# A change to a kernel

A Trainium2 kernel in raw Bass. Each change is traced through the code before it is run; then its result is given, and at the end why.

## The inputs

From the reference program:

~~~python
kernel_name = 'mk_xattn_seq_d4_seqx_r8_57d083'
~~~

The reference program's inputs, by name, type and shape:

~~~text
x: float32 [4, 256, 256]
ctx_2048: float32 [4, 256, 256]
mask_BxS2_bf1: bool [4, 256]
mask_Bx1xSxS2_ff0: float32 [4, 1, 256, 256]
L0_xattn_ln1_scale: float32 [256]
L0_xattn_ln1_offset: float32 [256]
L0_xattn_wq1: float32 [256, 2048]
L0_xattn_bq1: float32 [2048]
L0_xattn_wk1: float32 [256, 2048]
L0_xattn_bk1: float32 [2048]
L0_xattn_wv1: float32 [256, 2048]
L0_xattn_bv1: float32 [2048]
L0_xattn_wo1: float32 [2048, 256]
L0_xattn_bo1: float32 [256]
L0_xattn_bias_k1: float32 [1, 1, 16, 128]
L0_xattn_bias_v1: float32 [1, 1, 16, 128]
L0_xattn_ln2_scale: float32 [256]
L0_xattn_ln2_offset: float32 [256]
L0_xattn_wq2: float32 [256, 2048]
L0_xattn_bq2: float32 [2048]
L0_xattn_wk2: float32 [256, 2048]
L0_xattn_bk2: float32 [2048]
L0_xattn_wv2: float32 [256, 2048]
L0_xattn_bv2: float32 [2048]
L0_xattn_wo2: float32 [2048, 256]
L0_xattn_bo2: float32 [256]
L0_xattn_bias_k2: float32 [1, 1, 16, 128]
L0_xattn_bias_v2: float32 [1, 1, 16, 128]
L0_xattn_ln_mlp_scale: float32 [256]
L0_xattn_ln_mlp_offset: float32 [256]
L0_xattn_w_fc1: float32 [256, 1024]
L0_xattn_b_fc1: float32 [1024]
L0_xattn_w_fc2: float32 [1024, 256]
L0_xattn_b_fc2: float32 [256]
L1_xattn_ln1_w: float32 [256]
L1_xattn_ln1_b: float32 [256]
L1_xattn_ln2_w: float32 [256]
L1_xattn_ln2_b: float32 [256]
L1_xattn_maa_x: float32 [256]
L1_xattn_maa_w1: float32 [256, 160]
L1_xattn_maa_w2: float32 [5, 32, 256]
L1_xattn_maa_stack: float32 [5, 256]
L1_xattn_time_decay: float32 [256]
L1_xattn_decay_w1: float32 [256, 64]
L1_xattn_decay_w2: float32 [64, 256]
L1_xattn_faaaa: float32 [32, 8]
L1_xattn_Wr: float32 [256, 256]
L1_xattn_Wk: float32 [256, 256]
L1_xattn_Wv: float32 [256, 256]
L1_xattn_Wg: float32 [256, 256]
L1_xattn_Wo: float32 [256, 256]
L1_xattn_gn_w: float32 [256]
L1_xattn_gn_b: float32 [256]
L1_xattn_ffn_maa_k: float32 [256]
L1_xattn_ffn_maa_r: float32 [256]
L1_xattn_ffn_Wk: float32 [256, 256]
L1_xattn_ffn_Wr: float32 [256, 256]
L1_xattn_ffn_Wv: float32 [256, 256]
L2_xattn_Wq: float32 [256, 256]
L2_xattn_Wk: float32 [256, 256]
L2_xattn_Wv: float32 [256, 256]
L2_xattn_Wo: float32 [256, 256]
L2_xattn_ln_gamma: float32 [256]
L2_xattn_ln_beta: float32 [256]
L2_xattn_gate: float32 [1]
L3_xattn_Wq: float32 [256, 256]
L3_xattn_bq: float32 [256]
L3_xattn_Wk: float32 [256, 64]
L3_xattn_bk: float32 [64]
L3_xattn_Wv: float32 [256, 64]
L3_xattn_bv: float32 [64]
L3_xattn_Wo: float32 [256, 256]
L3_xattn_bo: float32 [256]
L3_xattn_gamma: float32 [256]
L3_xattn_beta: float32 [256]
~~~

## The kernel

This version passes the check below. Parts that the changes do not touch are left out, as marked.

~~~python
from contextlib import ExitStack
import numpy as np
import concourse.bass as bass
from concourse import mybir
F32 = mybir.dt.float32
F32R = mybir.dt.float32r
U8 = mybir.dt.uint8
ALU = mybir.AluOpType
ACT = mybir.ActivationFunctionType
AX = mybir.AxisListType
P = 128
B, S, D = 4, 256, 256
TOK = B * S
NT = TOK // P
NC = D // P
# ... lines 16 to 34 left out
class Chip:
    def __init__(self, nc, stack):
        self.nc = nc
        def sb(name, shape, dt=F32):
            return stack.enter_context(nc.sbuf_tensor(name, shape, dt))
# ... lines 40 to 46 left out
        self.psum = stack.enter_context(nc.psum_tensor("psum", [P, 8, BANK], F32))
        self.semaphores = []
    def semaphore(self, name):
# ... lines 50 to 56 left out
    def vec(self, name, c, i=0):
        r = VROWS[name] + i
        return self.vecs[:, c, r:r + 1]
def tiles_of(dram):
    return dram.rearrange("b (u p) d -> p (b u) d", p=P)
class LayerNorm:
    def __init__(self, chip, stack, tag, rows, scale_of, offset_of, eps, hi=None, lo=None, plain=None, bank=0, room=None):
        sb = lambda n, s: stack.enter_context(chip.nc.sbuf_tensor(f"{tag}_{n}", s, F32))
        self.tag, self.chip, self.rows, self.scale_of, self.offset_of, self.eps = tag, chip, rows, scale_of, offset_of, float(eps)
        self.hi, self.lo, self.plain, self.bank, self.ready = hi, lo, plain, bank, None
        self.xn, self.full = room if room else (sb("normed", [P, NT, D]), sb("full", [P, 4, BANK]) if hi is not None else None)
        self.bn, self.mv, self.ve, self.rstd = sb("bn", [P, NT, 6]), sb("mean_var", [P, NT, 2]), sb("var_eps", [P, NT]), sb("rstd", [P, NT])
        self.stats, self.aggr, self.var_ok, self.rstd_ok, self.normed, self.turned, self.full_ok, self.hi_ok, self.turned_out = (
            chip.semaphore(f"{tag}_{n}") for n in ("stats", "aggr", "var_ok", "rstd_ok", "normed", "turned", "full_ok", "hi_ok", "turned_out"))
    def piece(self, t, n):
        return t[:, n % 2, (n // 2) * HALF:(n // 2 + 1) * HALF]
    def gpsimd(self, pool):
        for h in range(2):
            four = slice(4 * h, 4 * h + 4)
            pool.wait_ge(self.var_ok, h + 1)
            pool.tensor_tensor(self.rstd[:, four], self.ve[:, four], self.chip.expo[:, four], ALU.pow).then_inc(self.rstd_ok, 1)
        if self.hi is not None:
            for n in (0, 2):
                pool.wait_ge(self.hi_ok, n + 1)
                pool.tensor_tensor(self.piece(self.lo, n), self.full[:, n, :], self.piece(self.hi, n).bitcast(F32), ALU.subtract)
    def statistics(self, dve, h):
        if self.ready:
            dve.wait_ge(self.ready[0], self.ready[1] + 2 * h + 2)
        for j in range(4 * h, 4 * h + 4):
            dve.bn_stats(self.bn[:, j, :], self.rows[:, j, :]).then_inc(self.stats, 1)
        for j in range(4 * h, 4 * h + 4):
            dve.wait_ge(self.stats, j + 1)
            dve.bn_aggr(self.mv[:, j, :], self.bn[:, j, :]).then_inc(self.aggr, 1)
        dve.wait_ge(self.aggr, 4 * h + 4)
        dve.tensor_scalar(self.ve[:, 4 * h:4 * h + 4], self.mv[:, 4 * h:4 * h + 4, 1], self.eps, None, ALU.add).then_inc(self.var_ok, 1)
    def normalise(self, dve, h):
        dve.wait_ge(self.rstd_ok, h + 1)
        for j in range(4 * h, 4 * h + 4):
            dve.tensor_scalar(self.xn[:, j, :], self.rows[:, j, :], self.mv[:, j, 0:1], self.rstd[:, j:j + 1], ALU.subtract, ALU.mult).then_inc(self.normed, 1)
# ... lines 96 to 102 left out
    def tensor(self, pe):
        for n in range(4):
            half, c = n // 2, n % 2
            pe.wait_ge(self.normed, half * 4 + 4)
            for t in range(4):
                mm = pe.transpose(self.chip.psum[:, self.bank + n, t * P:(t + 1) * P], self.xn[:, half * 4 + t, c * P:(c + 1) * P], self.chip.ident[:, :])
            mm.then_inc(self.turned, 1)
    def scalar(self, act):
        for n in range(4):
            half, c = n // 2, n % 2
            src = self.chip.psum[:, self.bank + n, :]
            act.wait_ge(self.turned, n + 1)
            if self.hi is not None:
                act.activation(self.full[:, n, :], src, ACT.Identity, scale=self.scale_of(c), bias=self.offset_of(c)).then_inc(self.full_ok, 1)
            else:
                act.activation(self.plain(c, half), src.rearrange("p (b s) -> p b s", b=2), ACT.Identity, scale=self.scale_of(c), bias=self.offset_of(c)).then_inc(self.turned_out, 1)
def run_layernorm(chip, ln, prefetch=None, turns=(), vector_then=None, scalar_then=None):
    ps = chip.psum
    t_full, t_read = chip.semaphore(f"{ln.tag}_also_turned"), chip.semaphore(f"{ln.tag}_also_read")
    jobs = [(rows, out, n) for rows, out in turns for n in range(4)]
    bank = lambda k: ps[:, (4 + k) % 8, :]
    with chip.nc.Block() as block:
        if prefetch:
            block.sync(prefetch)
        block.gpsimd(ln.gpsimd)
        @block.tensor
        def _(pe):
            for k, (rows, _out, n) in enumerate(jobs):
                for t in range(4):
                    mm = pe.transpose(bank(k)[:, t * P:(t + 1) * P], rows[:, (n % 2) * 4 + t, (n // 2) * P:(n // 2 + 1) * P], chip.ident[:, :])
                mm.then_inc(t_full, 1)
            if jobs:
                pe.wait_ge(t_read, len(jobs))
            ln.tensor(pe)
        @block.scalar
        def _(act):
            for k, (_rows, out, n) in enumerate(jobs):
                act.wait_ge(t_full, k + 1)
                act.activation(out[:, n // 2, (n % 2) * HALF:(n % 2 + 1) * HALF], bank(k), ACT.Copy).then_inc(t_read, 1)
            ln.scalar(act)
            if scalar_then:
                scalar_then(act)
        @block.vector
        def _(dve):
            ln.statistics(dve, 0)
            ln.statistics(dve, 1)
            ln.normalise(dve, 0)
            ln.normalise(dve, 1)
            ln.cut(dve)
            if vector_then:
                vector_then(dve)
QUAD = 4
NQ = H0 // QUAD
HB = B // 2
HT = HALF // P
# ... lines 158 to 189 left out
def stage_layer0(chip, d, raw, prefetch):
    nc, ps = chip.nc, chip.psum
# ... lines 192 to 205 left out
    with ExitStack() as st:
        sb = lambda n, s, t=F32: st.enter_context(nc.sbuf_tensor(f"a_{n}", s, t))
        sem = lambda n: chip.semaphore(f"a_{n}")
# ... lines 209 to 220 left out
        one = sb("ones", [P, 2])
# ... lines 222 to 227 left out
        bn, mv, ve, rstd = sb("ln_bn", [P, HT, 6]), sb("ln_mean_var", [P, HT, 2]), sb("ln_var_eps", [P, HT]), sb("ln_rstd", [P, HT])
# ... lines 229 to 251 left out
        two = lambda ap: ap.rearrange("p (b s) -> p b s", b=HB)
        def later(order, what, steps):
# ... lines 254 to 264 left out
        with nc.Block() as block:
            @block.sync
            def _(sp):
                def weights(n, j):
# ... lines 269 to 281 left out
                    dst = raw[n][:, :, :]
                    if j == LOOPS and n == 'v':
                        dst = dst.rearrange("p c (f n) -> p (c f) n", n=D)
# ... lines 285 to 385 left out
            def _(pe):
# ... lines 387 to 403 left out
                for i in range(-1, LOOPS + 1):
                    for s in ORDER[i]:
# ... lines 406 to 410 left out
                        if k == 'C':
                            half = i + 1
# ... lines 413 to 514 left out
            def _(act):
# ... lines 516 to 524 left out
                for i in range(-1, LOOPS + 1):
                    for s in act_order(ORDER[i]):
                        k, m = s[0], int(s[1])
                        n = USE.get((i, s))
                        if k == 'E':
# ... lines 530 to 533 left out
                            for q in range(2):
                                act.activation(prob[:, m % 4, q, 0:S + 1], s_bank(g)[:, q, 0:S + 1], ACT.Exp,
                                               bias=negm[:, m % 4, q:q + 1], accum_out=tot[:, m % 4, q:q + 1]).then_inc(s_exp, 1)
# ... lines 537 to 574 left out
            def _(dve):
# ... lines 576 to 612 left out
                for i in range(-1, LOOPS + 1):
                    e = event_of(i)
                    t0 = e % 2 * HT
                    for s in dve_order(ORDER[i]):
# ... lines 617 to 665 left out
                        elif k in 'QK':
# ... lines 667 to 671 left out
                            else:
                                dve.scalar_tensor_tensor(k_lo[:, m, :, 0:S], two(acc(n)), hv(att_of(i + 1), 1)[:, hh:hh + 1], k_hi[:, m, :, 0:S].bitcast(F32),
                                                         ALU.add, ALU.subtract).then_inc(acc_free, 1)
                                if m == QUAD - 1:
                                    key_columns(i + 1)
                        elif k == 'V':
                            dve.wait_ge(acc_hi, HI[i, s] + 1)
                            dve.tensor_tensor(v_lo[:, m, :], acc(n), v_hi[:, m, :].bitcast(F32), ALU.subtract).then_inc(acc_free, 1)
                        elif k == 'A':
                            hh = head(i, m)
                            dve.wait_ge(acc_hi, HI[i, s] + 1)
                            dve.scalar_tensor_tensor(c_lo[:, m, :], acc(n), hv(att_of(i), 4)[:, hh:hh + 1], c_hi[:, m, :].bitcast(F32),
                                                     ALU.add, ALU.subtract).then_inc(acc_free, 1)
# ... lines 685 to 687 left out
                        elif k == 'B':
# ... lines 689 to 697 left out
                            dve.tensor_tensor(bvo[0:H0, a, :], bvo[0:H0, a, :], acc(n)[0:H0, 0:D], ALU.add).then_inc(acc_free, 1)
                        elif k == 'O':
                            rows = slice(half_of(i - 1) * HT + 2 * m, half_of(i - 1) * HT + 2 * m + 2)
                            dve.wait_ge(acc_full, n + 1)
                            dve.tensor_tensor(chip.x[:, rows, :], chip.x[:, rows, :], acc(n).rearrange("p (j n) -> p j n", j=2), ALU.add).then_inc(acc_free, 1)
                        elif k == 'F':
                            j = m + (8 if i == LOOPS else 0)
                            dst = [u_of(a, c, m) for a, c in ((q_hi, k_hi), (q_lo, k_lo))]
                            dve.wait_ge(acc_hi, HI[i, s] + 1)
                            dve.tensor_copy(dst[0], two(u[:, j % UB, :])).then_inc(acc_free, 1)
                            dve.wait_ge(acc_free, n + 1)
                            dve.tensor_tensor(dst[1], two(u[:, j % UB, :]), dst[0].bitcast(F32), ALU.subtract).then_inc(u_ok, 1)
                        elif k == 'G':
                            half = m // 2
                            rows = slice(half * HT + 2 * (m % 2), half * HT + 2 * (m % 2) + 2)
                            dve.wait_ge(acc_full, n + 1)
                            dve.wait_ge(b2_ok, half + 1)
                            dve.tensor_tensor(chip.x[:, rows, :], chip.x[:, rows, :], acc(n).rearrange("p (j n) -> p j n", j=2), ALU.add).then_inc(acc_free, 1)
E1 = 256
H1, S1 = 32, 8
KM = 32
NMIX = 5
KD = 64
L1_WEIGHTS = ['Wr', 'Wk', 'Wv', 'Wg', 'Wo', 'ffn_Wk', 'ffn_Wr', 'ffn_Wv']
R1 = S + 1
def layer1_memory(chip, st, d, raw):
    nc = chip.nc
    sb = lambda n, s: st.enter_context(nc.sbuf_tensor(f"r_{n}", s, F32))
    place = [raw[n][:, :, i * E1:(i + 1) * E1] for n in 'qkv' for i in range(2)] + [raw['o'][:, 2 * i:2 * i + 2, :] for i in range(2)]
    w = dict(zip(L1_WEIGHTS, place))
    m = {'w': w, 'maa_w1': sb("maa_w1", [P, NC, NMIX * KM]), 'maa_w2': sb("maa_w2", [P, E1]), 'maa_w2e': sb("maa_w2e", [KM, E1]),
         'decay_w1': sb("decay_w1", [P, NC, KD]), 'decay_w2': sb("decay_w2", [KD, E1]),
         's0': sb("s0", [P, NC, B, S1]), 'ld': chip.semaphore("ld_layer1")}
    ld = m['ld']
    count = [0]
    def load(sp):
        def go(dst, src):
            sp.dma_start(dst, src).then_inc(ld, 16)
            count[0] += 16
        for b in range(B):
            go(m['s0'][:, :, b, :], d['ctx_2048'][b, 2:2 + S1, :].rearrange("r (q e) -> (r q) e", e=S1).rearrange("(c p) e -> p c e", p=P))
        go(m['maa_w1'][:, :, :], d['L1_xattn_maa_w1'].rearrange("(c p) n -> p c n", p=P))
        go(m['maa_w2'][:, :], d['L1_xattn_maa_w2'][0:4].rearrange("i k n -> (i k) n"))
        go(m['maa_w2e'][:, :], d['L1_xattn_maa_w2'][4])
        go(m['decay_w1'][:, :, :], d['L1_xattn_decay_w1'].rearrange("(c p) n -> p c n", p=P))
        go(m['decay_w2'][:, :], d['L1_xattn_decay_w2'])
        for n in L1_WEIGHTS:
# ... lines 745 to 751 stand in the diff
    with ExitStack() as st:
        sb = lambda n, s, t=F32: st.enter_context(nc.sbuf_tensor(f"mix_{n}", s, t))
        sem = lambda n: chip.semaphore(f"mix_{n}")
        sx = sb("shift", [P, NC, B, S])
        first = sb("first", [P, NC, B, S])
        lowA, lowB = sb("lowA", [P, TOK]), sb("lowB", [KM, TOK])
        scaled = sb("scaled", [P, 2, NC, TOK])
        mixed = sb("mixed", [P, 3, NC, TOK])
        e1 = sb("e1", [P, 2, BANK])
        th = sb("th", [P, 2, BANK])
        same = sb("same_head", [P, P])
        dmask = sb("d_mask", [P, S1])
        spread = sb("spread", [P, S1, P], F32R)
        gather = sb("gather", [P, S1, P])
# ... lines 766 to 772 stand in the diff
        ruk, ru = first, mixed[:, 0]
        z = [mixed[:, 2], sx[:, :, :, :].rearrange("p c b s -> p c (b s)")]
        att, sq = scaled[:, 0], scaled[:, 1]
        dec = flat(first[0:KD, 0, :, :])
# ... lines 777 to 785 stand in the diff
        issue = [key for u in uses if u[0] not in turn.values() for key in [u[:2]] + ([(turn[u[0]], u[1])] if u[0] in turn else [])]
        made = {key: i + 1 for i, key in enumerate(issue)}
        nth = lambda i: sum(u[2] == uses[i][2] for u in uses[:i + 1])
        last_read = lambda i: made[('d1', 1) if ORDER[i - 3] == 'w' else ('p' + ORDER[i - 3], 3)]
# ... lines 790 to 804 stand in the diff
        bh = lambda n: slice(2 * (n % 2), 2 * (n % 2) + 2)
        kv_of = lambda c: ps[:, 2 * c:2 * c + 2, :].rearrange("p h n -> p (h n)")
        cm_first, cm_shifted, cm_mixed, k_full, relu_ok, kk_ok, r_full, tanh_ok, o2_full, t_ok = (
            chip.semaphore(f"cm_{n}") for n in ("first", "shifted", "mixed", "k_full", "relu_ok", "kk_ok", "r_full", "tanh_ok", "v_full", "t_ok"))
        sx2, xr = wT, first
        xk = rT[:, :, :].rearrange("p c (b s) -> p c b s", s=S)
        kk = state[:, 0].rearrange("p c b s -> p c (b s)")
        tanh_r = state[:, 1].rearrange("p c b s -> p (c b s)").rearrange("p (t n) -> p t n", n=D)
        gated_v = scaled[:, 0].rearrange("p c n -> p (c n)").rearrange("p (t n) -> p t n", n=D)
        two = lambda q: slice(2 * q, 2 * q + 2)
        def channel_mix_vector(dve):
            def mix(dst, name, h):
                for c in range(NC):
                    dve.wait_ge(cm_shifted, 2 * h + c + 1)
                    dve.scalar_tensor_tensor(dst[:, c, two(h), :], sx2[:, c, two(h), :], chip.vec(name, c), xe[:, c, two(h), 1:R1], ALU.mult, ALU.add).then_inc(cm_mixed, 1)
            def square(c, h):
                dve.wait_ge(relu_ok, 2 * h + c + 1)
                n = 2 * c + h
                dve.scalar_tensor_tensor(kk[:, c, half(n)], ps[:, n, :], 0.0, kk[:, c, half(n)], ALU.max, ALU.mult).then_inc(kk_ok, 1)
            dve.wait_ge(cm_first, 1)
            for h in range(2):
                dve.wait_ge(ln.turned_out, 2 * h + 2)
                for c in range(NC):
                    dve.tensor_tensor(sx2[:, c, two(h), :], xe[:, c, two(h), 0:S], xe[:, c, two(h), 1:R1], ALU.subtract).then_inc(cm_shifted, 1)
# ... lines 829 to 835 left out
            for q in range(4):
                dve.wait_ge(o2_full, q + 1)
                dve.wait_ge(tanh_ok, q + 1)
                dve.scalar_tensor_tensor(gated_v[:, two(q), :], tanh_r[:, two(q), :], 1.0, ps[:, 2 * (q % 2) + q // 2, :].rearrange("p (j n) -> p j n", j=2), ALU.add, ALU.mult).then_inc(t_ok, 1)
                dve.wait_ge(t_ok, q + 1)
                dve.scalar_tensor_tensor(chip.x[:, two(q), :], gated_v[:, two(q), :], 0.5, chip.x[:, two(q), :], ALU.mult, ALU.add)
        def channel_mix_scalar(act):
            for h in range(2):
                for c in range(NC):
                    n = 2 * c + h
                    act.wait_ge(k_full, 2 * h + c + 1)
                    act.activation(kk[:, c, half(n)], ps[:, n, :], ACT.Relu).then_inc(relu_ok, 1)
                for q in (2 * h, 2 * h + 1):
                    act.wait_ge(r_full, q + 1)
                    act.activation(tanh_r[:, two(q), :], ps[:, 4 + q, :].rearrange("p (j n) -> p j n", j=2), ACT.Tanh, scale=0.5).then_inc(tanh_ok, 1)
        def channel_mix_tensor(pe):
            for h in range(2):
                pe.wait_ge(cm_mixed, 4 * h + 2)
                for c in range(NC):
                    n = 2 * c + h
                    for k in range(NC):
                        mm = pe.matmul(ps[:, n, :], w['ffn_Wk'][:, k, c * P:(c + 1) * P], flat(xk[:, k, two(h), :]), start=k == 0, stop=k == NC - 1)
                    mm.then_inc(k_full, 1)
                pe.wait_ge(cm_mixed, 4 * h + 4)
                pe.wait_ge(ln.turned_out, 4)
                for t in range(4 * h, 4 * h + 4):
                    for k in range(NC):
                        mm = pe.matmul(ps[:, 4 + t // 2, (t % 2) * D:(t % 2 + 1) * D], xr[:, k, t // 2, (t % 2) * P:(t % 2 + 1) * P], w['ffn_Wr'][:, k, :], start=k == 0, stop=k == NC - 1)
                    if t % 2:
                        mm.then_inc(r_full, 1)
            for t in range(NT):
                q = t // 2
                if t % 4 == 0:
                    pe.wait_ge(kk_ok, 2 * (t // 4) + 2)
                for k in range(NC):
                    mm = pe.matmul(ps[:, 2 * (q % 2) + q // 2, (t % 2) * D:(t % 2 + 1) * D], kk[:, k, t * P:(t + 1) * P], w['ffn_Wv'][:, k, :], start=k == 0, stop=k == NC - 1)
# ... lines 872 to 877 stand in the diff
                    n, bank = num[key], bank_of(key)
                    prior = [i for i in range(n) if bank_of(uses[i][:2]) == bank]
                    if prior:
                        pe.wait_ge(act_free if uses[prior[-1]][2] == 'act' else dve_free, nth(prior[-1]))
                    return ps[:, bank, :]
                def product(key, weight, cols, src, rows=P):
                    out = begin(key)[0:rows, :]
                    for c in range(NC):
                        mm = pe.matmul(out, weight[:, c, cols], src(c), start=c == 0, stop=c == NC - 1)
                    mm.then_inc(full, 1)
                def spread_values(e, c):
                    if c == 0:
# ... lines 890 to 904 stand in the diff
                    if key == ('pg', 0):
# ... lines 906 to 918 stand in the diff
                        else:
                            lhs, rhs = m['maa_w2e'][:, c * P:(c + 1) * P], lowB[:, half(n)]
                        tile = (KM * i, 0) if i < 4 else (0, 0)
                        pe.matmul(out, lhs, rhs, start=True, stop=True, tile_position=tile).then_inc(full, 1)
                    elif what == 'd1':
                        if n == 0:
                            pe.wait_ge(mix_dve, 1)
                            pe.wait_ge(mix_pool, 1)
                        product(key, m['decay_w1'], slice(0, KD), lambda c: mixed[:, 0, c, half(n)], KD)
                    elif what == 'd2':
                        pe.wait_ge(dec_ok, 2)
                        out = begin(key)
                        pe.matmul(out, m['decay_w2'][:, (n // 2) * P:(n // 2 + 1) * P], dec[:, half(n)], start=True, stop=True).then_inc(full, 1)
                    else:
# ... lines 933 to 936 left out
                        product(key, w['W' + what[1]], slice((n // 2) * P, (n // 2 + 1) * P), lambda c: mixed[:, i % 3, c, half(n)])
                def gather_outputs(g, cs):
                    for c in cs:
                        pe.wait_ge(z_ok, NC * g + c + 1)
                        for n in (2 * c, 2 * c + 1):
                            mm = pe.matmul(ps[:, 4 + n, :], gather[:, g, :], z[g % 2][:, c, half(n)], start=g == 0, stop=g == S1 - 1)
                            if g == S1 - 1:
                                mm.then_inc(g_full, 1)
                    if g < S1 - 1 and 1 in cs:
                        mm.then_inc(g_full, 1)
                def gather_bonus(n):
                    if n == 0:
                        pe.wait_ge(centre_ok, 1)
                    pe.wait_ge(ru_v, n // 2 + 1)
                    pe.matmul(ps[:, 4 + n, :], centre[:, :], att[:, n // 2, half(n)], start=False, stop=False)
                for e in range(2, S1):
                    spread_values(e, 0)
                    if e == S1 - 1:
                        gather_outputs(e - LATE, range(NC))
# ... lines 956 to 962 stand in the diff
                        pe.wait_ge(ru_read, 4)
                    if e < S1 - 1:
                        gather_outputs(e - LATE, range(NC))
                    if e >= 5:
                        gather_bonus(e - 5)
                gather_bonus(3)
                gather_outputs(S1 - 2, range(NC))
                gather_outputs(S1 - 1, range(NC))
                for n in range(4):
                    pe.wait_ge(sq_ok, n + 1)
                    pe.matmul(ps[:, n, :], same[:, :], sq[:, n // 2, half(n)], start=True, stop=True).then_inc(var_full, 1)
                for t in range(NT):
# ... lines 975 to 977 left out
                        if t == 0:
                            pe.wait_ge(log_ok, 4)
                    for c in range(NC):
                        mm = pe.matmul(ps[:, t // 2, (t % 2) * D:(t % 2 + 1) * D], z[0][:, c, t * P:(t + 1) * P], w['Wo'][:, c, :], start=c == 0, stop=c == NC - 1)
                    if t % 2:
                        mm.then_inc(o_full, 1)
                ln.tensor(pe)
# ... lines 985 to 997 stand in the diff
                for e in range(S1):
                    dve.tensor_scalar(spread[:, e, :], same[:, :], dmask[:, e:e + 1], None, ALU.mult).then_inc(spread_ok, 1)
                dve.scalar_tensor_tensor(centre[:, :], same[:, :], -1.0 / S1, chip.ident[:, :], ALU.mult, ALU.add).then_inc(centre_ok, 1)
                for e in range(S1):
                    dve.tensor_scalar(gather[:, e, :], same[:, :], -1.0 / S1, None, ALU.mult).then_inc(gather_low, 1)
                for e in range(S1):
                    dve.wait_ge(gather_low, e + 1)
                    dve.tensor_scalar(gather[:, e, e:P:S1], same[:, e:P:S1], 1.0 - 1.0 / S1, None, ALU.mult).then_inc(gather_ok, 1)
                def scale(i, x, n):
                    c, h = ch(n)
                    dve.wait_ge(full, made['m' + x, n])
                    dve.scalar_tensor_tensor(batches(scaled[:, i % 2, c, half(n)]), batches(ps[:, bank_of(('m' + x, n)), :]),
                                             chip.vec('L1_xattn_maa_stack', c, MIX[x]), sx[:, c, bh(n), :], ALU.add, ALU.mult).then_inc(dve_free, 1)
                def values_low(c):
                    dve.wait_ge(v_hi_ok, c + 1)
                    dve.tensor_tensor(v_lo[:, c, :, 0:R1], vT[:, c, :, :], v_hi[:, c, :, 0:R1].bitcast(F32), ALU.subtract).then_inc(v_lo_ok, 1)
                for i, x in enumerate(ORDER):
# ... lines 1015 to 1034 stand in the diff
                        dve.tensor_tensor_scan(flat(state[:, e % 2, c, :, :]), flat(wT[:, c, :, :]), kv_of(c), 0.0, ALU.mult, ALU.add).then_inc(st_ok, 1)
                        if (e, c) == LAST:
                            dve.wait_ge(g_full, S1 - 2)
# ... lines 1038 to 1048 stand in the diff
                    dve.scalar_tensor_tensor(att[:, n // 2, half(n)], ps[:, 4 + n, :], chip.vec('L1_xattn_gn_w', n // 2), sq[:, n // 2, half(n)], ALU.mult, ALU.mult).then_inc(gn_ok, 1)
# ... lines 1050 to 1055 stand in the diff
                    norm(i)
                    if i:
                        gate(i - 1)
                gate(3)
                dve.tensor_copy(xe[:, :, :, 0:1], chip.vecs[:, :, PREV:PREV + B].unsqueeze(3)).then_inc(cm_first, 1)
                for q in range(4):
                    dve.wait_ge(o_full, q + 1)
                    dve.scalar_tensor_tensor(chip.x[:, 2 * q:2 * q + 2, :], ps[:, q, :].rearrange("p (j n) -> p j n", j=2), 0.5,
                                             chip.x[:, 2 * q:2 * q + 2, :], ALU.mult, ALU.add).then_inc(x_ok, 1)
                    if q % 2:
                        ln.statistics(dve, q // 2)
                for h in range(2):
                    ln.normalise(dve, h)
                channel_mix_vector(dve)
            @block.gpsimd
            def _(pool):
# ... lines 1072 to 1078 stand in the diff
                pool.wait_ge(mats, 2)
                pool.affine_select(out=v, in_=v, compare_op=ALU.is_ge, fill=0.0, base=S1 - 1, pattern=[[S1, HP], [0, S1]], channel_multiplier=-1).then_inc(mats, 1)
                for i, x in enumerate(ORDER):
                    pool.wait_ge(dve_free, nth(num[('m' + x, 3)]))
                    if i >= 3:
                        pool.wait_ge(full, last_read(i))
                    pool.tensor_tensor(batches(mixed[:, i % 3, 1, :]), batches(scaled[:, i % 2, 1, :]), cur(1), ALU.add).then_inc(mix_pool, 1)
                pool.wait_ge(act_free, nth(num['pr', 3]))
                for e in range(S1):
                    if e >= 2:
                        pool.wait_ge(g_full, e - 1)
                    for c in range(NC):
                        if (e, c) == LAST:
                            continue
                        pool.wait_ge(st_ok, e * NC + c + 1)
                        pool.tensor_tensor(z[e % 2][:, c, :], rT[:, c, :], flat(state[:, e % 2, c, :, :]), ALU.mult).then_inc(z_ok, 1)
                    if e == 0:
# ... lines 1096 to 1101 stand in the diff
                        pool.tensor_tensor(batches(att[:, c, :]), batches(ru[:, c, :]), vT[:, c, :, 1:R1], ALU.mult).then_inc(ru_v, 1)
# ... lines 1103 to 1121 stand in the diff
                            act.wait_ge(act_free, nth(i))
                            act.sem_inc(dec_ok, 2)
                    elif what == 'd2':
                        act.activation(e1[:, n % 2, :], src, ACT.Exp, bias=chip.vec('L1_xattn_time_decay', c)).then_inc(act_free, 1)
                        act.wait_ge(act_free, nth(i))
                        act.activation(wT[:, c, bh(n), 1:S], batches(e1[:, n % 2, :])[:, :, 0:S - 1], ACT.Exp, scale=-1.0).then_inc(e_ok, 1)
                        act.wait_ge(e_ok, n + 1)
                    elif what in ('pk', 'pv'):
                        act.activation((kT if what == 'pk' else vT)[:, c, bh(n), 1:R1], batches(src), ACT.Copy).then_inc(act_free, 1)
                        if what == 'pv' and h == 1:
                            act.wait_ge(act_free, nth(i))
                            act.wait_ge(mats_zero, 3)
                            act.activation(v_hi[:, c, :, 0:R1], vT[:, c, :, :], ACT.Copy).then_inc(v_hi_ok, 1)
                    elif what == 'pr':
# ... lines 1136 to 1144 stand in the diff
                for i, n in enumerate(SEQ):
                    act.wait_ge(var_full, n + 1)
                    act.activation(sq[:, n // 2, half(n)], ps[:, n, :], ACT.Ln, scale=1.0 / S1, bias=epsc[:, :]).then_inc(log_ok, 1)
                for i, n in enumerate(SEQ):
                    act.wait_ge(log_ok, i + 1)
                    act.activation(sq[:, n // 2, half(n)], sq[:, n // 2, half(n)], ACT.Exp, scale=-0.5).then_inc(rstd_ok, 1)
                ln.scalar(act)
# ... lines 1152 to 1180 left out
def last_layers_orders():
# ... lines 1182 to 1213 left out
    bank, earlier, held, ring = {}, {}, {}, 0
# ... lines 1215 to 1267 left out
def layers_2_and_3(chip, d, out):
    nc, ps = chip.nc, chip.psum
    pe_order, act_order, dve_order, bank_of, earlier, behind = last_layers_orders()
# ... lines 1271 to 1278 left out
    with ExitStack() as st:
        sb = lambda n, s, t=F32: st.enter_context(nc.sbuf_tensor(n, s, t))
        sem = lambda n: chip.semaphore(f"t_{n}")
# ... lines 1282 to 1294 left out
        bn, mv, ve, rstd = sb("fin_bn", [P, NT, 6]), sb("fin_mean_var", [P, NT, 2]), sb("fin_var_eps", [P, NT]), sb("fin_rstd", [P, NT])
# ... lines 1296 to 1309 left out
        f_full, act_free, dve_free, hi_ok = sem("piece_full"), sem("piece_read_act"), sem("piece_read_dve"), sem("hi_ok")
        s_full, s_read, shifted, act_shifted, turned, exp_ok, a_done, kept = (
            sem(n) for n in ("scores_full", "scores_read", "shifted", "shifted_act", "turned", "exp_ok", "sums_done", "sums_kept"))
        zeroed, placed, scaled, ones, bo_ok, mask_ok, mask_steps, gate_ok, inv_ok, bias_ok = (
            sem(n) for n in ("zeroed", "placed", "scaled", "ones", "bo_ok", "mask_ok", "mask_steps", "gate_ok", "inv_ok", "bias_ok"))
        stats, aggr, var_ok, rstd_ok, y_ok, z_ok, o_ok, stored = (
            sem(f"fin_{n}") for n in ("stats", "aggr", "var_ok", "rstd_ok", "y_ok", "z_ok", "o_ok", "stored"))
        ln = LayerNorm(chip, st, "ln_ctx", chip.ctx, lambda c: chip.vec('L2_xattn_ln_gamma', c), lambda c: chip.vec('L2_xattn_ln_beta', c),
                       EPS0, room=(pT[:, 0:4, :].rearrange("p k (u n) -> p (k u) n", u=2), None))
# ... lines 1319 to 1342 left out
        with nc.Block() as block:
# ... lines 1344 to 1365 left out
            def _(pe):
# ... lines 1367 to 1380 left out
                def piece(p):
                    kind, bank = p[0], ps[:, bank_of['F', p], :]
# ... lines 1383 to 1504 left out
            def _(act):
                def evict(p):
# ... lines 1507 to 1520 left out
                    else:
                        _, l, h, c = p
                        r = P if kind == 'Q' else SMALL[l].KR
                        dst = (q_hi if kind == 'Q' else k_hi)[0:r, c, :]
# ... lines 1525 to 1564 left out
            def _(dve):
                inverses = [0]
                def evict(p):
# ... lines 1568 to 1602 left out
                    else:
                        _, l, b = p
                        two = chip.x[:, 2 * b:2 * b + 2, :]
# ... lines 1606 to 1664 left out
            def _(pool):
# ... lines 1666 to 1691 left out
                def add_bias(b):
                    r = ROWS.index('L3_xattn_bo')
                    made(pool, ('XT3', b))
                    two = chip.x[:, 2 * b:2 * b + 2, :]
                    pool.tensor_tensor(two, two, chip.rows[:, r:r + 1, :].to_broadcast([P, 2, D]), ALU.add).then_inc(bo_ok, 1)
                def extras(i):
# ... lines 1698 to 1701 left out
                    if i == 8:
                        pool.wait_ge(ld['q3'], 16)
                        pool.tensor_scalar(w3['q'][:, :, :], w3['q'][:, :, :], -SMALL[3].scale, None, ALU.mult).then_inc(scaled, 1)
                    if i == 10:
                        pool.tensor_scalar(nq[:, :].unsqueeze(2), chip.vecs[:, :, VROWS['L3_xattn_bq']:VROWS['L3_xattn_bq'] + 1], -SMALL[3].scale, None, ALU.mult).then_inc(bias_ok, 1)
                        clear(selq[3][:].rearrange("p a g j r w -> p (a g j r w)").bitcast(F32))
                    for k in range(4):
# ... lines 1709 to 1712 left out
                        if i == 40 + 3 * k:
                            pool.wait_ge(ld['mask3'], 16)
                            two = mask3[:, 2 * k:2 * k + 2, :]
                            pool.tensor_scalar(two, two, -1.0, None, ALU.mult).then_inc(mask_ok, 1)
# ... lines 1717 to 1738 left out
                for i in range(HEADS):
                    if not on_scalar(i):
                        pool.wait_ge(s_read, i + 1)
                        pool.tensor_tensor(sc[:, i % SC, :, :], sc[:, i % SC, :, :],
                                           m[:, i % SC, :].unsqueeze(2).to_broadcast([P, 2, S]), ALU.subtract).then_inc(shifted, 1)
                    extras(i)
                inverse_deviation(B - 1)
def build(nc, d, out):
    with ExitStack() as stack:
        chip = Chip(nc, stack)
        with ExitStack() as l01:
            raw = {n: l01.enter_context(nc.sbuf_tensor(f"w{n}_raw", [P, QUAD, D] if n == 'o' else [P, NC, BANK], F32)) for n in 'qkvo'}
# ... lines 1751 to 1754 left out
            def context_again(sp):
                sp.dma_start(chip.ctx[:, 0:HT, :], tiles_of(d['ctx_2048'])[:, 0:HT, :]).then_inc(ld_ctx, 16)
                sp.wait_ge(ld_ctx, 16)
            with ExitStack() as l1:
                sb = lambda n, s: l1.enter_context(nc.sbuf_tensor(n, s, F32))
                xe = sb("xn_T", [P, NC, B, R1])
                def ln_l1(i):
# ... lines 1762 to 1775 stand in the diff
_DIRECT += [f'L1_xattn_{n}' for n in ('maa_w1', 'maa_w2', 'decay_w1', 'decay_w2')]
_DIRECT += ['mask_BxS2_bf1', 'mask_Bx1xSxS2_ff0', 'L2_xattn_gate', 'L3_xattn_bk', 'L3_xattn_bv'] + [f'L3_xattn_W{n}' for n in 'qkvo']
_TURNED = [f'L1_xattn_{n}' for n in L1_WEIGHTS] + [f'L2_xattn_W{n}' for n in 'qkvo']
def kernel(**inputs):
    import numpy as _np
    import concourse.bacc as _bacc
    from concourse import mybir as _mybir
# ... lines 1783 to 1785 left out
    laid['vecs'] = _np.concatenate([_np.reshape(inputs[n], (-1, D)) for n in VECS]
                                   + [_np.reshape(inputs['ctx_2048'][:, i], (-1, D)) for i in range(2)], 0)
# ... lines 1788 to 1794 left out
    out = nc.dram_tensor("out_0_dram", (B, S, D), F32, kind="ExternalOutput").ap()
# ... lines 1796 to 1798 left out
~~~

## The check

Each version is built for the chip and then run in the instruction-level simulator with its race detector on. The run must end, and the outputs must be finite and agree with the reference within bounds. A version can fail by a data race, a semaphore race, a deadlock, NaN or inf, wrong values, a read of memory that it has not written, or a refusal by the build. The simulator fills memory that was never written with NaN and refuses most reads of bytes that still belong to an earlier tile. The race detector takes semaphore waits and drains, with what follows from them, as order. Queue order serves between TensorE's matmuls and transposes, except in the row-tile case below; on another engine it does not order a compute instruction's write after an earlier compute instruction's read, whatever the distance. It also counts as data races, when nothing orders them, two engines on one PSUM bank and 32-partition quadrant, reads included; two matmuls from different row tiles of one tiling mode into one bank and quadrant; and two Pool instructions in which different Q7 cores both read or both write the same 16 partitions, the cores being counted from each operand's start partition. A wait on an engine's compute instruction covers its earlier compute instructions. Most reads of SBUF or PSUM bytes last written under another tensor's name are refused, padding included.

## Change 1, to the kernel above

~~~diff
--- before.py
+++ after.py
@@ -745,7 +745,7 @@
             go(w[n][:, :, :], d[f'L1_xattn_{n}_T'].rearrange("(c p) n -> p c n", p=P))
         sp.wait_ge(ld, count[0])
     return m, load
-def stage_rwkv(chip, m, xe, kT, vT, rT, wT, gT, make_ln):
+def stage_layer1(chip, m, xe, kT, vT, rT, wT, gT, make_ln, prefetch):
     nc, ps = chip.nc, chip.psum
     w = m['w']
     HP = P // S1
@@ -766,7 +766,7 @@
         centre = sb("centre", [P, P])
         v_hi, v_lo = sb("v_hi", [P, NC, B, R1 + 1], F32R), sb("v_lo", [P, NC, B, R1 + 1], F32R)
         state = sb("state", [P, 2, NC, B, S])
-        epsc = sb("eps", [P, 1])
+        epsc, one = sb("eps", [P, 1]), sb("one", [P, 1])
         cur = lambda c: xe[:, c, :, 1:R1]
         flat = lambda ap: ap.rearrange("p b s -> p (b s)")
         batches = lambda ap: ap.rearrange("p (b s) -> p b s", s=S)
@@ -777,9 +777,9 @@
         tanh_of = lambda n: (th if n < 2 else e1)[:, n % 2, :]
         MIX = {'w': 1, 'k': 0, 'v': 2, 'r': 3, 'g': 4}
         ORDER = 'wkvrg'
-        BANKS = {'low': (0, 1, 2, 3), 'mw': (4, 5, 6, 7), 'mk': (0, 1, 2, 3), 'd1': (4, 5), 'mv': (6, 7, 0, 1), 'mr': (2, 3, 4, 5),
-                 'pk': (6, 7, 0, 1), 'd2': (2, 3, 4, 5), 'pv': (6, 7, 4, 5), 'mg': (6, 7, 4, 5), 'pr': (6, 7, 4, 5), 'pg': (6, 7, 4, 5)}
-        uses = [(what, n, 'dve' if what[0] == 'm' or what == 'pg' else 'act') for what in BANKS for n in range(len(BANKS[what]))]
+        BANKS = {'low': (0, 1), 'mw': (4, 5, 6, 7), 'mk': (0, 1, 2, 3), 'logate': (4, 5), 'd1': (6, 7), 'mv': (4, 5, 0, 1), 'mr': (2, 3, 6, 7),
+                 'pk': (4, 5, 0, 1), 'd2': (2, 3, 6, 7), 'mg': (0, 1, 4, 5), 'pv': (6, 7, 2, 3), 'pr': (4, 5, 6, 7), 'pg': (4, 5, 6, 7)}
+        uses = [(what, n, 'dve' if what[0] == 'm' else 'act') for what in BANKS for n in range(len(BANKS[what]))]
         num = {u[:2]: i for i, u in enumerate(uses)}
         bank_of = lambda key: BANKS[key[0]][key[1]]
         turn = {'mw': 'mk', 'mv': 'mr'}
@@ -790,15 +790,16 @@
         full, act_free, dve_free, shifted, first_ok, low_ok, mix_dve, mix_pool, dec_ok, e_ok, th_ok = (
             sem(n) for n in ("full", "act_read", "dve_read", "shifted", "first_ok", "low_ok", "mixed_dve",
                              "mixed_pool", "dec_ok", "e_ok", "th_ok"))
-        (mats, dmask_ok, spread_ok, gather_ok, gather_low, centre_ok, mats_zero, v_hi_ok, v_lo_ok, uk_ok, ruk_ok, v_full, kv_ok, s0_ok, st_ok, z_ok, g_full, ru_full, ru_v, att_ok,
+        (mats, dmask_ok, spread_ok, gather_ok, gather_low, centre_ok, ones_ok, th_more, gate_ok, mats_zero, v_hi_ok, v_lo_ok, uk_ok, ruk_ok, v_full, kv_ok, s0_ok, st_ok, z_ok, g_full, ru_full, ru_v, att_ok,
          sq_ok, var_full, log_ok, rstd_ok, gn_ok, gated, o_full, ru_read, x_ok) = (
-            sem(n) for n in ("mats", "dmask_ok", "spread_ok", "gather_ok", "gather_low", "centre_ok", "first_zero", "v_hi_ok", "v_lo_ok", "uk_ok", "ruk_ok", "v_full", "kv_ok", "s0_ok",
+            sem(n) for n in ("mats", "dmask_ok", "spread_ok", "gather_ok", "gather_low", "centre_ok", "ones_ok", "th_more", "gate_ok", "first_zero", "v_hi_ok", "v_lo_ok", "uk_ok", "ruk_ok", "v_full", "kv_ok", "s0_ok",
                              "states_ok", "z_ok", "gathered", "ru_full", "ru_v", "gn_read", "squared", "var_full",
                              "log_ok", "rstd_ok", "normed", "gated", "out_full", "ru_read", "x_ok"))
         LATE = 2
         LAST = (S1 - 1, NC - 1)
         SEQ = (0, 2, 1, 3)
-        ln = make_ln(st, bank=4, room=(mixed[:, 1].rearrange("p c (t n) -> p (c t) n", n=D), None))
+        room = (mixed[:, 1].rearrange("p c (t n) -> p (c t) n", n=D), None)
+        ln1, ln = make_ln(1)(st, bank=4, room=room), make_ln(2)(st, bank=4, room=room)
         ln.ready = (x_ok, 0)
         ch = lambda n: (n // 2, n % 2)
         half = lambda n: slice((n % 2) * HALF, (n % 2 + 1) * HALF)
@@ -872,6 +873,7 @@
                 if t % 2:
                     mm.then_inc(o2_full, 1)
         with nc.Block() as block:
+            block.sync(prefetch)
             @block.tensor
             def _(pe):
                 def begin(key):
@@ -890,15 +892,21 @@
                         pe.wait_ge(spread_ok, e + 1)
                     if e == 0:
                         pe.wait_ge(v_lo_ok, c + 1)
-                        pe.wait_ge(act_free, nth(num['d2', 1]))
+                        if c == 0:
+                            pe.wait_ge(dve_free, nth(num['mg', 1]))
+                        else:
+                            pe.wait_ge(act_free, nth(num['pv', 3]))
                     else:
                         pe.wait_ge(st_ok, (e - 1) * NC + c + 1)
                     for n in (2 * c, 2 * c + 1):
                         out = batches(ps[:, n, :])
                         pe.matmul(out, spread[:, e, :], v_hi[:, c, bh(n), 0:S], start=True, stop=False)
                         pe.matmul(out, spread[:, e, :], v_lo[:, c, bh(n), 0:S], start=False, stop=True).then_inc(v_full, 1)
+                ln1.tensor(pe)
                 for key in issue:
                     what, n = key
+                    if key == ('mw', 0):
+                        pe.wait_ge(ln1.turned_out, 4)
                     if key == ('pr', 0):
                         spread_values(0, 0)
                         spread_values(0, 1)
@@ -906,13 +914,16 @@
                         spread_values(1, 0)
                     if key == ('pg', 2):
                         spread_values(1, 1)
-                    if what == 'low':
-                        pe.wait_ge(first_ok, 2)
+                    if what in ('low', 'logate'):
+                        pe.wait_ge(first_ok, NC * n + NC)
                         src = lambda c: flat(first[:, c, bh(n), :])
-                        product(key, m['maa_w1'], slice(0, P) if n < 2 else slice(P, NMIX * KM), src, P if n < 2 else KM)
+                        if what == 'low':
+                            product(key, m['maa_w1'], slice(0, P), src)
+                        else:
+                            product(key, m['maa_w1'], slice(P, NMIX * KM), src, KM)
                     elif what[0] == 'm':
                         i, (c, _h) = MIX[what[1]], ch(n)
-                        pe.wait_ge(low_ok, 4)
+                        pe.wait_ge(low_ok, 4 if i == 4 else 2)
                         out = begin(key)
                         if i < 4:
                             lhs, rhs = m['maa_w2'][KM * i:KM * i + KM, c * P:(c + 1) * P], lowA[KM * i:KM * i + KM, half(n)]
@@ -956,7 +967,7 @@
                     spread_values(e, 1)
                     if e == 2:
                         pe.wait_ge(ruk_ok, NC)
-                        pe.wait_ge(dve_free, nth(num['pg', 3]))
+                        pe.wait_ge(act_free, nth(num['pg', 3]))
                         for n in range(4):
                             pe.matmul(ps[:, 4 + n, :], same[:, :], flat(ruk[:, n // 2, bh(n), :]), start=True, stop=True).then_inc(ru_full, 1)
                         pe.wait_ge(gather_ok, S1)
@@ -985,13 +996,19 @@
                 channel_mix_tensor(pe)
             @block.vector
             def _(dve):
+                for h in range(2):
+                    ln1.statistics(dve, h)
+                for h in range(2):
+                    ln1.normalise(dve, h)
                 dve.tensor_copy(xe[:, :, :, 0:1], chip.vecs[:, :, PREV + B:PREV + 2 * B].unsqueeze(3)).then_inc(shifted, 1)
                 dve.wait_ge(shifted, 1)
-                for c in range(NC):
-                    dve.tensor_tensor(sx[:, c, :, :], xe[:, c, :, 0:S], cur(c), ALU.subtract).then_inc(shifted, 1)
-                for c in range(NC):
-                    dve.wait_ge(shifted, c + 2)
-                    dve.scalar_tensor_tensor(first[:, c, :, :], sx[:, c, :, :], chip.vec('L1_xattn_maa_x', c), cur(c), ALU.mult, ALU.add).then_inc(first_ok, 1)
+                for h in range(2):
+                    for c in range(NC):
+                        dve.wait_ge(ln1.turned_out, NC * h + c + 1)
+                        dve.tensor_tensor(sx[:, c, two(h), :], xe[:, c, two(h), 0:S], xe[:, c, two(h), 1:R1], ALU.subtract).then_inc(shifted, 1)
+                    for c in range(NC):
+                        dve.wait_ge(shifted, NC * h + c + 2)
+                        dve.scalar_tensor_tensor(first[:, c, two(h), :], sx[:, c, two(h), :], chip.vec('L1_xattn_maa_x', c), xe[:, c, two(h), 1:R1], ALU.mult, ALU.add).then_inc(first_ok, 1)
                 dve.tensor_reduce(dmask[:, :], chip.ident[:, :].rearrange("p (h e) -> p e h", e=S1), AX.X, ALU.add).then_inc(dmask_ok, 1)
                 dve.wait_ge(mats, 3)
                 dve.wait_ge(dmask_ok, 1)
@@ -1015,20 +1032,19 @@
                     if i >= 2:
                         dve.wait_ge(mix_pool, i - 1)
                     for n in range(4):
-                        if x == 'g' and n % 2 == 0:
-                            values_low(n // 2)
                         scale(i, x, n)
                     dve.wait_ge(dve_free, nth(num[('m' + x, 3)]))
                     if i >= 3:
                         dve.wait_ge(full, last_read(i))
                     dve.tensor_tensor(batches(mixed[:, i % 3, 0, :]), batches(scaled[:, i % 2, 0, :]), cur(0), ALU.add).then_inc(mix_dve, 1)
+                for c in range(NC):
+                    values_low(c)
                 for e in range(S1):
                     for c in range(NC):
-                        for n in (2 * c, 2 * c + 1):
-                            dve.wait_ge(v_full, 4 * e + n + 1)
-                            dve.tensor_tensor(batches(ps[:, n, :]), kT[:, c, bh(n), 0:S], batches(ps[:, n, :]), ALU.mult).then_inc(kv_ok, 1)
-                        dve.wait_ge(kv_ok, 4 * e + 2 * c + 2)
-                        dve.tensor_copy(batches(kv_of(c))[:, :, 0:1], m['s0'][:, c, :, e:e + 1]).then_inc(s0_ok, 1)
+                        dve.wait_ge(v_full, 4 * e + 2 * c + 2)
+                        later = batches(kv_of(c))[:, :, 1:S]
+                        dve.tensor_tensor(later, kT[:, c, :, 1:S], later, ALU.mult).then_inc(kv_ok, 1)
+                        dve.wait_ge(kv_ok, e * NC + c + 1)
                         dve.wait_ge(s0_ok, e * NC + c + 1)
                         if e >= 2:
                             dve.wait_ge(z_ok, (e - 2) * NC + c + 1)
@@ -1038,11 +1054,6 @@
                             dve.wait_ge(st_ok, S1 * NC)
                             dve.wait_ge(z_ok, S1 * NC - 1)
                             dve.tensor_tensor(z[e % 2][:, c, :], rT[:, c, :], flat(state[:, e % 2, c, :, :]), ALU.mult).then_inc(z_ok, 1)
-                    if e == 1:
-                        for n in range(4):
-                            c, h = ch(n)
-                            dve.wait_ge(th_ok, n + 1)
-                            dve.scalar_tensor_tensor(gT[:, c, half(n)], tanh_of(n), 1.0, ps[:, bank_of(('pg', n)), :], ALU.add, ALU.mult).then_inc(dve_free, 1)
                 def norm(i):
                     n = SEQ[i]
                     dve.wait_ge(rstd_ok, i + 1)
@@ -1050,6 +1061,7 @@
                 def gate(i):
                     n = SEQ[i]
                     dve.wait_ge(gn_ok, i + 1)
+                    dve.wait_ge(gate_ok, 4)
                     dve.scalar_tensor_tensor(z[0][:, n // 2, half(n)], att[:, n // 2, half(n)], chip.vec('L1_xattn_gn_b', n // 2), gT[:, n // 2, half(n)],
                                              ALU.add, ALU.mult).then_inc(gated, 1)
                 for i in range(4):
@@ -1072,7 +1084,9 @@
                 for t in (kT, vT, wT):
                     pool.memset(t[:, :, :, 0:1], 0.0).then_inc(mats_zero, 1)
                 pool.memset(epsc[:, :], EPS0)
+                pool.memset(one[:, :], 1.0).then_inc(ones_ok, 1)
                 pool.memset(same[:, :], 1.0).then_inc(mats, 1)
+                ln1.gpsimd(pool)
                 v = same[:, :].rearrange("p (h e) -> p h e", e=S1)
                 pool.wait_ge(mats, 1)
                 pool.affine_select(out=v, in_=v, compare_op=ALU.is_ge, fill=0.0, base=0, pattern=[[-S1, HP], [0, S1]], channel_multiplier=1).then_inc(mats, 1)
@@ -1096,6 +1110,11 @@
                         for c in range(NC):
                             pool.wait_ge(uk_ok, c + 1)
                             pool.tensor_tensor(flat(ruk[:, c, :, :]), rT[:, c, :], flat(ruk[:, c, :, :]), ALU.mult).then_inc(ruk_ok, 1)
+                    if e in (2, 5):
+                        for n in (0, 1) if e == 2 else (2, 3):
+                            pool.wait_ge(th_more, n + 1)
+                            pool.wait_ge(act_free, nth(num['pg', n]))
+                            pool.tensor_tensor(gT[:, n // 2, half(n)], tanh_of(n), gT[:, n // 2, half(n)], ALU.mult).then_inc(gate_ok, 1)
                     if e in (3, 4):
                         c = e - 3
                         pool.wait_ge(ru_read, 4)
@@ -1103,19 +1122,32 @@
                 ln.gpsimd(pool)
             @block.scalar
             def _(act):
+                def first_states(e, c):
+                    act.wait_ge(v_full, 4 * e + 2 * c + 2)
+                    act.activation(batches(kv_of(c))[:, :, 0:1], m['s0'][:, c, :, e:e + 1], ACT.Copy).then_inc(s0_ok, 1)
+                ln1.scalar(act)
+                act.wait_ge(ones_ok, 1)
                 for i, (what, n, reader) in enumerate(uses):
                     c, h = ch(n)
                     src = ps[:, bank_of((what, n)), :]
-                    if reader == 'act' or what == 'pg':
+                    if what == 'pr' and n == 0:
+                        first_states(0, 0)
+                        first_states(0, 1)
+                    if what == 'pg' and n % 2 == 0:
+                        first_states(1, n // 2)
+                    if reader == 'act':
                         act.wait_ge(full, made[what, n])
                     if what == 'pg':
                         act.activation(tanh_of(n), src, ACT.Tanh, scale=0.5).then_inc(th_ok, 1)
-                    elif what == 'low':
-                        dst, src = (lowA[:, half(n)], src) if n < 2 else (lowB[:, half(n)], src[0:KM, :])
+                        act.activation(gT[:, c, half(n)], src, ACT.Copy).then_inc(act_free, 1)
+                        act.wait_ge(th_ok, n + 1)
+                        act.activation(tanh_of(n), tanh_of(n), ACT.Identity, bias=one[:, :]).then_inc(th_more, 1)
+                    elif what in ('low', 'logate'):
+                        dst, src = (lowA[:, half(n)], src) if what == 'low' else (lowB[:, half(n)], src[0:KM, :])
                         act.activation(dst, src, ACT.Tanh).then_inc(act_free, 1)
-                        if n == 3:
+                        if n == 1:
                             act.wait_ge(act_free, nth(i))
-                            act.sem_inc(low_ok, 4)
+                            act.sem_inc(low_ok, 2)
                     elif what == 'd1':
                         act.activation(dec[:, half(n)], src[0:KD, :], ACT.Tanh).then_inc(act_free, 1)
                         if n == 1:
@@ -1136,9 +1168,13 @@
                         act.activation(rT[:, c, half(n)], src, ACT.Copy).then_inc(act_free, 1)
                         if h == 1:
                             act.activation(ruk[:, c, :, :], kT[:, c, :, 1:R1], ACT.Identity, scale=chip.vec('L1_xattn_faaaa', c)).then_inc(uk_ok, 1)
-                for n in range(4):
-                    act.wait_ge(ru_full, n + 1)
-                    act.activation(ru[:, n // 2, half(n)], ps[:, 4 + n, :], ACT.Copy).then_inc(ru_read, 1)
+                for e in range(2, S1):
+                    for c in range(NC):
+                        first_states(e, c)
+                    if e == 2:
+                        for n in range(4):
+                            act.wait_ge(ru_full, n + 1)
+                            act.activation(ru[:, n // 2, half(n)], ps[:, 4 + n, :], ACT.Copy).then_inc(ru_read, 1)
                 for n in range(4):
                     act.wait_ge(g_full, S1 + n)
                     act.activation(sq[:, n // 2, half(n)], ps[:, 4 + n, :], ACT.Square).then_inc(sq_ok, 1)
@@ -1762,14 +1798,12 @@
                     return lambda stack, **place: LayerNorm(chip, stack, f"ln_r{i}", chip.x, lambda c: chip.vec(f'L1_xattn_ln{i}_w', c),
                                                             lambda c: chip.vec(f'L1_xattn_ln{i}_b', c), EPS0,
                                                             plain=lambda c, half: xe[:, c, 2 * half:2 * half + 2, 1:R1], **place)
-                with ExitStack() as st:
-                    run_layernorm(chip, ln_l1(1)(st), context_again)
                 with ExitStack() as seq:
                     sq = lambda n, s: seq.enter_context(nc.sbuf_tensor(n, s, F32))
                     kT, vT = sq("k_T", [P, NC, B, R1]), sq("v_T", [P, NC, B, R1])
                     wT = sq("w_T", [P, NC, B, S])
                     rT, gT = sq("r_T", [P, NC, TOK]), sq("g_T", [P, NC, TOK])
-                    stage_rwkv(chip, m, xe, kT, vT, rT, wT, gT, ln_l1(2))
+                    stage_layer1(chip, m, xe, kT, vT, rT, wT, gT, ln_l1, context_again)
         chip.renew_semaphores()
         layers_2_and_3(chip, d, out)
 _DIRECT = ['x', 'ctx_2048'] + [f'L0_xattn_w{n}{a}' for a in (1, 2) for n in 'qkvo'] + ['L0_xattn_w_fc1', 'L0_xattn_w_fc2']
~~~

### Trace

1. Hunks in order.
- The stage is renamed `stage_layer1` and takes `prefetch`. `one` [P,1] is added.
- `BANKS` is redrawn: `low` keeps 2 pieces, `logate` takes the other 2, and `pg` becomes an `act` reader.
- Semaphores `ones_ok`, `th_more` and `gate_ok` are added. `ln1` and `ln` share a `room` in `mixed[:, 1]`.
- `block.sync(prefetch)` moves into this block.
- PE: `ln1.tensor`, new waits for `spread_values(0, c)`, `first_ok` by half, and `low_ok` 2 or 4. The wait before `ru_full` moves to `act_free`.
- DVE: `ln1` statistics and normalise, shift by halves, `values_low` after `mg`. The key product now covers columns 1:S only. The `s0` copy and the gate product leave this engine.
- Pool: memset of `one`, `ln1.gpsimd`, and the gate product on `gT`.
- ACT: `first_states`, `ln1.scalar`, and a copy and a +1 for `pg`.
- Build: the separate layernorm block goes.

2. Does the first layernorm hand over properly? `ln1.tensor` fills banks 4 to 7 and `ln1.scalar` reads them. `mw` 0 waits `ln1.turned_out` 4, while `low` uses banks 0 and 1, so they do not meet. `xn` in `mixed[:, 1]` is next written in the `k` round. DVE gets there after a `full` count whose PE instruction follows the transposes. That count closes it.

3. Shift by halves. The column copy brings `shifted` to 1. h=0 brings 2 and 3, and the reads wait 2 and 3. h=1 brings 4 and 5, and the reads wait `NC*1+c+2` = 4 and 5. `turned_out` is waited at 1, 2, 3, 4, matching n = 2*half + c in `ln1.scalar`. `low` 0 waits `first_ok` 2 and `low` 1 waits 4. The counts agree.

4. Bank reuse, by `uses` order. `mk` 0 in bank 0 waits `low` 0. `logate` 0 in bank 4 waits `mw` 0 (`dve_free` 1). `d1` 0 in bank 6 waits `mw` 2 (3). `mv` 0 in bank 4 waits `logate` 0 (`act_free` 3). `mr` 0 in bank 2 waits `mk` 2 (7), and `mr` 2 in bank 6 waits `d1` 0. `pk` 0 waits `mv` 0, and `d2` 0 waits `mr` 0. `mg` 0 in bank 0 waits `pk` 2, `pv` 0 in bank 6 waits `d2` 2, `pr` 0 in bank 4 waits `mg` 2, and `pg` waits `pr`. DVE reads in the order w, k, v, r, g, which is the order of its entries in `uses`, so the `nth` counts are meaningful.

5. Could `dec`, which lies over `first`, be written before `logate` reads `first`? ACT writes `dec` after `full >= made['d1', n]`. PE issues `d1` after both `logate` pieces, and a wait on it covers the earlier matmuls. Not a fault. `low_ok` goes to 2 after `low` 1 and to 4 after `logate` 1. `mg` waits for 4 and the other mixes for 2.

6. Can PE, ACT and DVE block one another at `pr`? PE calls `spread_values(0, 0)`, which waits `v_lo_ok` 1 and `dve_free` of `mg` 1. DVE reaches `values_low` after the `g` round, and that needs `v_hi_ok` from ACT's `pv`. ACT then does `first_states(0, 0)`, waiting `v_full` 2, which PE raises before `pr` 0. No cycle. At `pg` 0, `spread_values(1, 0)` needs `st_ok` 1, whose scan needs `s0_ok` 1, already given. `first_states(1, 0)` then gets `v_full` 6. This also progresses.

7. Now the banks of the state input. For e=0, c=0 PE writes banks 0 and 1 and brings `v_full` to 2. DVE runs `dve.wait_ge(v_full, 4 * e + 2 * c + 2)`, which is 2, then `dve.tensor_tensor(later, kT[:, c, :, 1:S], later, ALU.mult)`. `later` is columns 1:256 of four batches in banks 0 and 1, all 128 partitions, read and written.

8. ACT runs `act.wait_ge(v_full, 4 * e + 2 * c + 2)`, also 2, then an activation into `batches(kv_of(c))[:, :, 0:1]`: column 0 of each of the same four batches, in the same banks 0 and 1. The bytes differ (columns 0, 256 against the rest), but bank and quadrants are the same. Is the pair ordered by something else?

9. From DVE to ACT: the product raises `kv_ok`, and its printed waiter is DVE itself (`e * NC + c + 1`). `first_states` has only the `v_full` wait. From ACT to DVE: `s0_ok` is waited after the product, just before the scan, so it orders the scan and not the product. Earlier waits help neither: ACT's last one before `first_states(0, 0)` belongs to `pv` 3, and DVE's before its product are `v_hi_ok` 2, then `v_full` 2. Neither covers the other's instruction.

10. A middle trip is the same. For e=3, c=1 both wait `v_full` 16 and touch banks 2 and 3. For e=7, c=0 both wait 30. Previously the `s0` copy sat on DVE behind `kv_ok`, so only one engine touched the bank. The Trainium skill's PSUM page says two engines on one bank and quadrant collide even at different columns, and must be guarded by bank, not by address.

11. Remaining places. `one` is written by Pool before `ones_ok`, and ACT waits for it. The Pool gate has SBUF operands only, and waits `th_more` n+1 and `act_free` of `pg` n. `tanh_of` is updated in place behind `th_ok` n+1. DVE's `gate` waits `gate_ok` 4, and Pool reaches 4 at e=5. The +1 is an `Identity` with a [P,1] bias, which is legal. `ru_full` on banks 4 to 7 waits `act_free` of `pg` 3, ACT's last `pg` read of PSUM. The space growth is a few hundred bytes per partition.

12. Weighing: nothing printed stops the build or deadlocks the block. The values would be right if the two engines did not collide. The unordered ACT write and DVE product on banks 0 and 1 is present at every (e, c), first at (0, 0), and no schedule contains an edge between them. The forecast is a data race reported as a PSUM bank conflict.

Verdict before the run: it fails with a data race (chance of passing: 4 in 100).

### Result

The version failed with a data race.

~~~text
PsumBankConflict: PSUM bank conflict (core 0): DVE READ(psum) and the earlier Activation WRITE(psum) both use PSUM bank 0, partitions 0-31, and nothing orders them: the earlier instruction is Activation instruction #722 and engine DVE is only synchronized with Activation instructions through #721.
Prior Instruction I-10630 : ACT Activation wait:S[mix_v_full]>=2 out=[dt.float32@psum_set:[[4096, 128], [256, 4]]] in=[dt.float32@r_s0_set:[[64, 128], [8, 4]], 0, 1, 0] func=ActivationFunctionType.Copy  update:S[mix_s0_ok]++1
Current Instruction I-10254 : DVE TensorTensor wait:S[mix_v_full]>=2 out=[dt.float32@psum_set+1:[[4096, 128], [256, 4], [1, 255]]] in=[dt.float32@k_T_set+1:[[2056, 128], [257, 4], [1, 255]], dt.float32@psum_set+1:[[4096, 128], [256, 4], [1, 255]]] op=AluOpType.mult  update:S[mix_kv_ok]++1
~~~

## Trying a fix

Steps 7 to 10 found it. The DVE product (I-10254) and Activation's `s0` copy (I-10630) both wait only `mix_v_full` 2, in bank 0; DVE is synchronized through Activation #721, not #722. `first_states` has to wait for the product's `kv_ok`; the scan already waits `s0_ok`, so the one helper mends every (e, c).

~~~diff
--- before.py
+++ after.py
@@ -1124,5 +1124,5 @@
             def _(act):
                 def first_states(e, c):
-                    act.wait_ge(v_full, 4 * e + 2 * c + 2)
+                    act.wait_ge(kv_ok, e * NC + c + 1)
                     act.activation(batches(kv_of(c))[:, :, 0:1], m['s0'][:, c, :, e:e + 1], ACT.Copy).then_inc(s0_ok, 1)
                 ln1.scalar(act)
~~~

Each bank pair now goes PE, DVE product, Activation copy, DVE scan. `kv_ok` rises once per (e, c), so the count is `e * NC + c + 1`, and it carries the `v_full` wait. The risk is a cycle: Activation waits for product (0, 0) before evicting `pr` 0, but that product needs only `pv`, `mg` and spreads issued before `pr`. Product (0, 1) needs `s0_ok` 1, already given. A race hidden by this early stop remains possible. Chance of passing: 80 in 100.

The patched version passed the check.

The run confirms that the new wait closes the race without deadlock; the patched version was not run on a chip. It cures the fault, giving up the copy's overlap with the product; `pr` 0's eviction also waits behind products (0, 0) and (0, 1). "has to wait" is too strong: an edge either way would do. "needs only" is false: DVE's earlier rounds also wait `mix_pool` and `pk` 3's `full`. No other printed place needs mending.

## Why change 1 failed

The deciding rule is on the Trainium skill's PSUM page and in the check: two engines may not use one bank and 32-partition quadrant unordered, even at disjoint columns. Before the change, the `s0` copy ran on DVE behind `kv_ok`.

A chip would be harmed when the accesses overlap: the page gives status 1004, wrong reads and mostly dropped writes. That overlap was not run here.

The trace in hindsight. Steps 7 to 9 decided it and hold. Step 10 is false in "so only one engine touched the bank": PE matmuls also write banks 0 to 3; the old kernel had PE plus DVE, ordered by `v_full` one way and by `st_ok` the other. Step 12 is false in placing the pair "on banks 0 and 1" at every (e, c): for c=1 it is on banks 2 and 3, as step 10 says. Step 2 names only DVE for the rewrite of `mixed[:, 1]`; Pool writes its c=1 half, behind `dve_free`, which closes it too. The pass settles in the simulator the doubts on bank reuse, `low_ok` and the shared `room`, whose lines the patched version leaves alone. It settles the cycle at `pr` as well, there with Activation's longer wait for `kv_ok` in place.

To carry over. When an operation on part of a PSUM bank moves to another engine, check that a semaphore wait or a drain, or what follows from them, orders it against every access of any other engine to that bank and quadrant, reads and other columns included; a shared wait on the producer orders neither against the other.
